# Key-sum path of the linear attention: per-tile accumulation on GpSimd, a ones-matmul over partitions, and the normaliser product and semaphore counts around it

A Trainium2 kernel in raw Bass, reviewed for correctness before it was run.

## The reference

~~~python
import numpy as np
import jax
import jax.numpy as jnp
def _softmax(x, axis=-1):
    return jax.nn.softmax(x, axis=axis)
def _gelu(x):
    return jax.nn.gelu(x, approximate=True)
def _silu(x):
    return jax.nn.silu(x)
def _sigmoid(x):
    return jax.nn.sigmoid(x)
def _layernorm(x, axis=-1, eps=1e-5):
    m = jnp.mean(x, axis=axis, keepdims=True)
    v = jnp.var(x, axis=axis, keepdims=True)
    return (x - m) / jnp.sqrt(v + eps)
def _scatter_add(tgt, idx, src, axis=0):
    return tgt.at[idx].add(src)
def _segment_sum(src, seg, n):
    return jax.ops.segment_sum(src, seg, n)
kernel_name = 'mk_conv_preact_d2_conv_nchw384_34d6cf'
def setup_inputs(seed: int = 0):
    np.random.seed(seed)
    _w = jnp.asarray
    def _rec_inputs():
        import jax
        import jax.numpy as jnp
        _gk = jax.random.key(seed)
        x = -0.0004039 + 1 * jax.random.normal(jax.random.fold_in(_gk, 1), (8, 384, 64, 64), jnp.float32)
        return x
    x = _rec_inputs()
    def _L0_conv_setup():
        import jax, jax.numpy as jnp
        import numpy as np
        THETA = 10000.0
        EMBED_DIM = 384
        NUM_HEADS = 6
        def apply_rope_2d(x):
            B, C, H, W = x.shape
            dim = C // 2
            inv = 1.0 / THETA ** (jnp.arange(0, dim, 2, dtype=x.dtype) / dim)
            fh = jnp.arange(H, dtype=x.dtype)[:, None] * inv[None, :]
            fw = jnp.arange(W, dtype=x.dtype)[:, None] * inv[None, :]
            fh_flat = jnp.broadcast_to(fh[:, None, :], (H, W, dim // 2)).reshape(H * W, dim // 2)
            fw_flat = jnp.broadcast_to(fw[None, :, :], (H, W, dim // 2)).reshape(H * W, dim // 2)
            x_seq = x.reshape(B, C, H * W).transpose(0, 2, 1)
            x_h, x_w = (x_seq[..., :dim], x_seq[..., dim:])
            def apply_rotary(t, f):
                cos = jnp.repeat(jnp.cos(f), 2, axis=-1)
                sin = jnp.repeat(jnp.sin(f), 2, axis=-1)
                t1, t2 = jnp.split(t, 2, axis=-1)
                rot = jnp.concatenate([-t2, t1], axis=-1)
                return t * cos + rot * sin
            x_h = apply_rotary(x_h, fh_flat)
            x_w = apply_rotary(x_w, fw_flat)
            x_out = jnp.concatenate([x_h, x_w], axis=-1)
            return x_out.transpose(0, 2, 1).reshape(B, C, H, W)
        def conv1x1(x, W, b):
            return jnp.einsum('oc,bchw->bohw', W, x) + b[None, :, None, None]
        key = jax.random.key(seed)
        ks = jax.random.split(key, 9)
        B, C, H, W = (8, EMBED_DIM, 64, 64)
        s = 1.0 / np.sqrt(C)
        inp = {'x': jax.random.normal(ks[0], (B, C, H, W), dtype=jnp.float32)}
        for i, name in enumerate(['q', 'k', 'v', 'fc']):
            inp[f'W{name}'] = jax.random.uniform(ks[1 + 2 * i], (C, C), dtype=jnp.float32, minval=-s, maxval=s)
            inp[f'b{name}'] = jax.random.uniform(ks[2 + 2 * i], (C,), dtype=jnp.float32, minval=-s, maxval=s)
        return inp
    _L0_conv_all = _L0_conv_setup()
    _L0_conv_in = {k: v for k, v in _L0_conv_all.items() if k in ('Wq', 'bq', 'Wk', 'bk', 'Wv', 'bv', 'Wfc', 'bfc', )}
    del _L0_conv_all
    def _L1_conv_setup():
        import jax, jax.numpy as jnp
        import numpy as np
        B, DIM, H, W = (2, 384, 256, 256)
        HID = DIM * 1
        P = 8
        key = jax.random.key(seed)
        k0, k1, k2, k3, k4 = jax.random.split(key, 5)
        x = jax.random.normal(k0, (B, DIM, H, W), jnp.float32)
        fft_filter = jax.random.normal(k1, (HID, P, P // 2 + 1), jnp.float32)
        w_in = jax.random.normal(k2, (HID, DIM), jnp.float32) * (1.0 / np.sqrt(DIM))
        w_dw = jax.random.normal(k3, (HID, 1, 3, 3), jnp.float32) * (1.0 / 3.0)
        w_out = jax.random.normal(k4, (DIM, HID // 2), jnp.float32) * (1.0 / np.sqrt(HID // 2))
        return {'x': x, 'fft_filter': fft_filter, 'w_in': w_in, 'w_dw': w_dw, 'w_out': w_out}
    _L1_conv_all = _L1_conv_setup()
    _L1_conv_in = {k: v for k, v in _L1_conv_all.items() if k in ('fft_filter', 'w_in', 'w_dw', 'w_out', )}
    del _L1_conv_all
    return {
        "x": x,
        "L0_conv_Wq": _L0_conv_in["Wq"],
        "L0_conv_bq": _L0_conv_in["bq"],
        "L0_conv_Wk": _L0_conv_in["Wk"],
        "L0_conv_bk": _L0_conv_in["bk"],
        "L0_conv_Wv": _L0_conv_in["Wv"],
        "L0_conv_bv": _L0_conv_in["bv"],
        "L0_conv_Wfc": _L0_conv_in["Wfc"],
        "L0_conv_bfc": _L0_conv_in["bfc"],
        "L1_conv_fft_filter": _L1_conv_in["fft_filter"],
        "L1_conv_w_in": _L1_conv_in["w_in"],
        "L1_conv_w_dw": _L1_conv_in["w_dw"],
        "L1_conv_w_out": _L1_conv_in["w_out"],
    }
def reference(x, L0_conv_Wq, L0_conv_bq, L0_conv_Wk, L0_conv_bk, L0_conv_Wv, L0_conv_bv, L0_conv_Wfc, L0_conv_bfc, L1_conv_fft_filter, L1_conv_w_in, L1_conv_w_dw, L1_conv_w_out):
    import jax
    import jax.numpy as jnp
    def _L0_conv_ref(x, Wq, bq, Wk, bk, Wv, bv, Wfc, bfc):
        import jax, jax.numpy as jnp
        import numpy as np
        THETA = 10000.0
        EMBED_DIM = 384
        NUM_HEADS = 6
        def apply_rope_2d(x):
            B, C, H, W = x.shape
            dim = C // 2
            inv = 1.0 / THETA ** (jnp.arange(0, dim, 2, dtype=x.dtype) / dim)
            fh = jnp.arange(H, dtype=x.dtype)[:, None] * inv[None, :]
            fw = jnp.arange(W, dtype=x.dtype)[:, None] * inv[None, :]
            fh_flat = jnp.broadcast_to(fh[:, None, :], (H, W, dim // 2)).reshape(H * W, dim // 2)
            fw_flat = jnp.broadcast_to(fw[None, :, :], (H, W, dim // 2)).reshape(H * W, dim // 2)
            x_seq = x.reshape(B, C, H * W).transpose(0, 2, 1)
            x_h, x_w = (x_seq[..., :dim], x_seq[..., dim:])
            def apply_rotary(t, f):
                cos = jnp.repeat(jnp.cos(f), 2, axis=-1)
                sin = jnp.repeat(jnp.sin(f), 2, axis=-1)
                t1, t2 = jnp.split(t, 2, axis=-1)
                rot = jnp.concatenate([-t2, t1], axis=-1)
                return t * cos + rot * sin
            x_h = apply_rotary(x_h, fh_flat)
            x_w = apply_rotary(x_w, fw_flat)
            x_out = jnp.concatenate([x_h, x_w], axis=-1)
            return x_out.transpose(0, 2, 1).reshape(B, C, H, W)
        def conv1x1(x, W, b):
            return jnp.einsum('oc,bchw->bohw', W, x) + b[None, :, None, None]
        B, C, H, W = x.shape
        nh = NUM_HEADS
        hd = C // nh
        scale = hd ** (-0.5)
        q = apply_rope_2d(conv1x1(x, Wq, bq))
        k = apply_rope_2d(conv1x1(x, Wk, bk))
        v = conv1x1(x, Wv, bv)
        def to_heads(t):
            return t.reshape(B, nh, hd, H * W).transpose(0, 1, 3, 2)
        q = jax.nn.elu(to_heads(q) * scale) + 1.0
        k = jax.nn.elu(to_heads(k)) + 1.0
        v = to_heads(v)
        kv = jnp.einsum('bhnd,bhne->bhde', k, v)
        k_sum = k.sum(axis=2)
        normalizer = jnp.einsum('bhnd,bhd->bhn', q, k_sum)[..., None]
        out = jnp.einsum('bhnd,bhde->bhne', q, kv) / (normalizer + 1e-06)
        out = out.transpose(0, 1, 3, 2).reshape(B, C, H, W)
        return conv1x1(out, Wfc, bfc)
    def _L1_conv_ref(x, fft_filter, w_in, w_dw, w_out):
        import jax, jax.numpy as jnp
        import numpy as np
        B, DIM, H, W = (2, 384, 256, 256)
        HID = DIM * 1
        P = 8
        b, c, h, w = x.shape
        hid = w_in.shape[0]
        hb, wb = (h // P, w // P)
        t = jnp.einsum('bchw,oc->bohw', x, w_in)
        tp = t.reshape(b, hid, hb, P, wb, P)
        tf = jnp.fft.rfft2(tp, axes=(3, 5))
        tf = tf * fft_filter[None, :, None, :, None, :]
        tp = jnp.fft.irfft2(tf, s=(P, P), axes=(3, 5))
        t = tp.reshape(b, hid, h, w)
        t = jax.lax.conv_general_dilated(t, w_dw, window_strides=(1, 1), padding='SAME', feature_group_count=hid, dimension_numbers=('NCHW', 'OIHW', 'NCHW'))
        x1, x2 = (t[:, :hid // 2], t[:, hid // 2:])
        g = jax.nn.gelu(x1, approximate=False) * x2
        return jnp.einsum('bchw,oc->bohw', g, w_out)
    def _gn(v, G=32, eps=1e-5):
        B_, C_, H_, W_ = v.shape
        g = v.reshape(B_, G, C_ // G, H_, W_)
        m = jnp.mean(g, axis=(2, 3, 4), keepdims=True)
        s = jnp.var(g, axis=(2, 3, 4), keepdims=True)
        return ((g - m) / jnp.sqrt(s + eps)).reshape(v.shape)
    def _ln_c(v, eps=1e-6):
        m = jnp.mean(v, axis=1, keepdims=True)
        s = jnp.var(v, axis=1, keepdims=True)
        return (v - m) / jnp.sqrt(s + eps)
    def _ln_t(v, eps=1e-5):
        m = jnp.mean(v, axis=-1, keepdims=True)
        s = jnp.var(v, axis=-1, keepdims=True)
        return (v - m) / jnp.sqrt(s + eps)
    def _to_tokens(v):
        B_, C_, H_, W_ = v.shape
        return v.reshape(B_, C_, H_ * W_).transpose(0, 2, 1)
    def _from_tokens(t, like):
        B_, C_, H_, W_ = like.shape
        return t.transpose(0, 2, 1).reshape(B_, C_, H_, W_)
    x = x + _L0_conv_ref(_gn(x), L0_conv_Wq, L0_conv_bq, L0_conv_Wk, L0_conv_bk, L0_conv_Wv, L0_conv_bv, L0_conv_Wfc, L0_conv_bfc)
    x = x + _L1_conv_ref(_gn(x), L1_conv_fft_filter, L1_conv_w_in, L1_conv_w_dw, L1_conv_w_out)
    return x
_drawn_inputs = setup_inputs
def setup_inputs(seed=0):
    import zlib
    import numpy as np
    out = dict(_drawn_inputs(seed))
    spreads = {}
    factors = {'L0_conv_Wq': 8.0,
     'L0_conv_bq': 200.0,
     'L0_conv_Wk': 8.0,
     'L0_conv_bk': 200.0,
     'L0_conv_Wv': 8.0,
     'L0_conv_bv': 2.791,
     'L0_conv_Wfc': 2.776}
    for name, (base, spread) in spreads.items():
        noise = np.random.default_rng([zlib.crc32(name.encode()), seed]).standard_normal(out[name].shape)
        drawn = base * np.exp(spread * noise) if base else spread * noise
        out[name] = jnp.asarray(drawn.astype(out[name].dtype))
    for name, factor in factors.items():
        out[name] = (out[name] * factor).astype(out[name].dtype)
    return out
~~~

## The kernel before

This version passed the check below.

Parts that the change does not touch are left out, as marked.

~~~python
import math
import numpy as np
import concourse.bass as bass
from concourse import mybir
from contextlib import ExitStack
B, C, H, W = 8, 384, 64, 64
NTOK = H * W
P = 128
KB = C // P
CHUNK = 512
NCH = NTOK // CHUNK
ROWS = CHUNK // W
TPC = CHUNK // P
NT = NCH * TPC
HEADS, HD = 6, 64
HALF = C // 2
ROT = HALF // 2
GROUP = C // 32
PATCH = 8
HP, WP = H + 2, W + 2
TAPS = 9
PE_TAPS, PE_BLOCKS = 1, 2
PE_LAST = (6, 6)
POOL_TAPS = 6
EARLY = [(1, 0), (2, 0), (1, 1), (3, 0), (2, 1), (4, 0), (3, 1), (5, 0), (4, 1), (5, 1)]
LATE = [(6, 2), (6, 0), (7, 2), (7, 0), (8, 2), (8, 0), (6, 1), (7, 1), (8, 1)]
NE = len(EARLY)
ND = NE + len(LATE)
LAST = [(6, 2), (6, 0), (7, 2), (7, 0), (8, 2), (8, 0), (6, 1), (7, 1), (8, 1)]
ND_IMAGE = (NCH - 1) * ND + len(LAST)
GN_EPS = 1e-5
NORM_EPS = 1e-6
THETA = 10000.0
GBLOCKS = [(k, m) for m in range(KB) for k in range(KB) if abs(k - m) <= 1]
# ... lines 35 to 96 left out
def build_program(nc, x, wqkv_t, bqk, bv, wfc_t, bfc, filt, w_in_t, w_dw, w_out_t,
                  cos_h, sin_h, cs_w, mats, gavg, rowpick, out, images=B):
    fp32, fp32r = mybir.dt.float32, mybir.dt.float32r
    ALU, ACT, AX = mybir.AluOpType, mybir.ActivationFunctionType, mybir.AxisListType
# ... lines 101 to 103 left out
    x1_dram = nc.dram_tensor("x1_scratch", (images, C, NTOK), fp32, kind="Internal").ap()
    x1_v = x1_dram.rearrange("b (k p) (c n) -> b p k c n", p=P, n=CHUNK)
    ctx = ExitStack()
    with ctx:
        def sb(name, shape, dt=fp32):
            return ctx.enter_context(nc.sbuf_tensor(name, shape, dt))
        def sem(name):
            return ctx.enter_context(nc.semaphore(name))
# ... lines 112 to 149 left out
        big = sb("big", [P, KB * HP * WP])
        q_all = big[:, 0:NT * C].rearrange("p (t c) -> p t c", c=C)
        first_x = big[:, 0:KB * NTOK].rearrange("p (c k n) -> p c k n", c=NCH, k=KB)
        filt_img = big[:, :].rearrange("p (k y z) -> p k y z", k=KB, z=WP)
        xr = sb("xr", [P, 2, KB, CHUNK])
        def overlay(*variants):
            made = []
            for variant in variants[:-1]:
                with ExitStack() as inner:
                    made.append([inner.enter_context(nc.sbuf_tensor(n, s, d)) for n, s, d in variant])
            made.append([sb(n, s, d) for n, s, d in variants[-1]])
            return made
        (kbc, mout_hi, mout_lo, qt_hi), (x_hi, x_lo) = overlay(
            [("kbc", [P, C], fp32), ("mout_hi", [P, KB, C], fp32r), ("mout_lo", [P, KB, C], fp32r),
             ("qt_hi", [P, 2, KB, CHUNK], fp32r)],
            [("x_hi", [P, 2, KB, CHUNK], fp32r), ("x_lo", [P, 2, KB, CHUNK], fp32r)])
        (kvfix, kdiag, kv_t), (qt_lo, ), (xa, ) = overlay(
            [("kvfix", [P, KB, P], fp32), ("kdiag", [P, KB, P], fp32), ("kv_t", [P, KB, P], fp32)],
            [("qt_lo", [P, 2, KB, CHUNK], fp32r)],
            [("xa", [P, 2, KB, CHUNK], fp32)])
        (w_raw, ), (qn, proj), (t1, t2, kt), (tb, gb, prod, gel) = overlay(
            [("w_raw", [P, KB, 3 * C], fp32)],
            [("qn", [P, 2, TPC, C], fp32), ("proj", [P, CHUNK], fp32)],
            [("t1", [P, 2, 2, 2, HALF], fp32), ("t2", [P, 2, 2, 2, HALF], fp32), ("kt", [P, 2, C], fp32)],
            [("tb", [P, 2, C], fp32), ("gb", [P, 2, C], fp32), ("prod", [P, 4, CHUNK], fp32),
             ("gel", [P, 2, CHUNK], fp32)])
        wout_raw = w_raw[:, 2, C:3 * C].rearrange("p (a n) -> p a n", a=2)
        vt = sb("vt", [P, 2, KB, P + 1])
        bank = [ctx.enter_context(nc.psum_tensor(f"bank{j}", [P, 512], fp32)) for j in range(8)]
        KVB = 6
        ABANK = ((0, 1, 2), (3, 4, 7))
        DFTB, INVB, OUTB = 2, 3, 4
        ACCB = (6, 7, 5)
        s_init = sem("s_init")
        s_cst = sem("s_cst")
        s_tab = sem("s_tab")
        s_late = sem("s_late")
        s_first = [sem(f"s_first{c}") for c in range(NCH)]
        s_raw = sem("s_raw")
# ... lines 189 to 195 left out
        s_st = [sem(f"s_st{j}") for j in range(2)]
        s_stat = sem("s_stat")
        s_x1s = sem("s_x1s")
        s_nrm = sem("s_nrm")
        s_hi = sem("s_hi")
        s_lo = sem("s_lo")
        s_xfree = sem("s_xfree")
        s_qkv = sem("s_qkv")
        s_rope = sem("s_rope")
        s_add = sem("s_add")
        s_exp = sem("s_exp")
        s_elu = sem("s_elu")
        s_v = sem("s_v")
        s_kv = sem("s_kv")
        s_kd = sem("s_kd")
        s_kp = sem("s_kp")
        s_ka = sem("s_ka")
        s_prod = sem("s_prod")
        s_nd = sem("s_nd")
        s_qn = sem("s_qn")
        s_qnp = sem("s_qnp")
        s_mlo = sem("s_mlo")
        s_tp = sem("s_tp")
        s_qt = sem("s_qt")
        s_ql = sem("s_ql")
        s_out = sem("s_out")
        s_res = sem("s_res")
        s_gs = sem("s_gs")
        s_gp = sem("s_gp")
        s_ga = sem("s_ga")
        s_tm = sem("s_tm")
# ... lines 227 to 239 left out
        s_rest = sem("s_rest")
        s_past = sem("s_past")
        AHEAD = {s_lo: 6, s_xfree: 2, s_rope: 2, s_v: 2, s_kv: 2, s_tp: 6, s_ql: 2, s_qnp: 1, s_res: 6, s_t: 2,
                 s_dft: 2, s_f: 2, s_inv: 2, s_img: 2, s_x1s: 2, s_out: 6, s_elu: 2, s_qn: 1,
                 s_gate: 2, s_gel: 2, s_rest: 2, s_st[0]: 16, s_st[1]: 16}
        def steps(total, body):
            for c in range(total):
                body(c, c // 2, c, c % 2)
        def within(edge, a, b, off=0):
            return edge is None or a <= edge + off < b
        def chunk_of(view, i, c):
            return view[ds(i, 1), :, :, ds(c, 1), :].rearrange("b p k c n -> (b p) k (c n)")
        SPLIT = [(0, HALF, HD ** -0.5), (HALF, 2 * HALF, 1.0), (2 * HALF, 3 * HALF, HD ** -0.5),
                 (3 * HALF, 4 * HALF, 1.0), (4 * HALF, 6 * HALF, 1.0)]
        TG = 2
        NCST = 7
        def slot_of(q):
            return q if q < 4 else q - 3
        def by_patches(ap):
            return ap.rearrange("p (r w s) -> p w r s", r=ROWS, s=16)
        def out_bank(c, m):
            if c == NCH - 1:
                return (ACCB[2], ACCB[0])[m % 2]
            return INVB if c == NCH - 2 and m == 1 else OUTB
        def dw_count(i, c, step, last=False):
            return i * ND_IMAGE + c * ND + ((LAST if last else EARLY + LATE).index(step) + 1)
        block = ctx.enter_context(nc.Block())
        @block.sync
        def _(sp):
            def first_load(c):
                sp.dma_start(first_x[:, c], x_v[0, :, :, c, :]).then_inc(s_first[c], 16)
            sp.dma_start(w_raw[:, :, :], wqkv_t.rearrange("(k p) n -> p k n", p=P)).then_inc(s_raw, 16)
            for c in range(3):
                first_load(c)
            sp.wait_ge(s_split, 1)
            sp.dma_start(w_raw[:, 0, C:3 * C], bqk[0:1, :].to_broadcast([P, 2 * C])).then_inc(s_raw, 16)
            sp.dma_start(w_raw[:, :, 0:C], w_in_t.rearrange("(k p) n -> p k n", p=P)).then_inc(s_raw, 16)
            for dst, src in ((t_mats, mats), (t_gavg, gavg), (t_rowpick, rowpick), (bfc_c, bfc), (wdw, w_dw),
                             (wout_raw, w_out_t)):
# ... lines 279 to 283 left out
            for c in range(2):
                sp.dma_start(xa[:, c], x_v[0, :, :, c, :]).then_inc(s_xa[c], 16)
            for dst, src in ((t_csw, cs_w), (t_cosh, cos_h), (t_sinh, sin_h)):
                sp.dma_start(dst[:], src).then_inc(s_tab, 16)
            sp.dma_start(bv_bc[:], bv[0:1, :].to_broadcast([P, C])).then_inc(s_late, 16)
            sp.dma_start(wfc[:], wfc_t.rearrange("(k p) n -> p k n", p=P)).then_inc(s_late, 16)
            def wait(sem, value):
                sp.wait_ge(sem, value)
                sp.sem_inc(s_past, 1)
            for i in range(images):
# ... lines 294 to 299 left out
                def load_a(c, h, edge, par):
                    wait(s_lo, (i * 16 + c) * 3 + 9)
                    sp.dma_start(xa[:, par], chunk_of(x_v, i, c + 2)).then_inc(s_xa[par], 16)
                    load_next(c + 2, h + 1, par)
                steps(NCH - 2, load_a)
# ... lines 305 to 318 left out
                def load_c(c, h, par):
                    wait(s_lo, (i * 16 + c + NCH) * 3 + 3)
                    wait(s_st[par], (i * 8 + h + 2) * 16)
                    sp.dma_start(xa[:, par], chunk_of(x1_v, i, c)).then_inc(s_xa[par], 16)
                for u in range(2):
                    wait(s_out, (i * 16 + (NCH - 1 + u)) * 3 + 6)
                    load_c(u, 0, u)
                def part_c(c, h, edge, par):
                    if within(edge, 0, NCH, 2):
                        load_c(c + 2, h + 1, par)
                    if edge in (NCH - 2, NCH - 1) and i + 1 < images:
                        wait(s_lo, (i * 16 + c + (NCH + 2)) * 3 + 3)
                        sp.dma_start(xa[:, par], chunk_of(x_v, i + 1, c - (NCH - 2)))\
                            .then_inc(s_xa[par], 16)
# ... lines 333 to 343 left out
        def _(gp):
# ... lines 345 to 347 left out
            for j, (s, n) in enumerate(AHEAD.items()):
                nc.gpsimd.memset(counted[:, j:j + 1], 0.0).then_inc(s, n)
            nc.gpsimd.memset(counted[:, len(AHEAD):], 0.0).then_inc(s_init, 1)
            def low_part(m, k, par, patches=False):
                gp.wait_ge(s_hi, m * 3 + (k + 1))
                dst, src, hi = x_lo[:, par, k], xa[:, par, k], x_hi[:, par, k].bitcast(fp32)
                if patches:
                    dst, hi = (ap.rearrange("p (w r s) -> p w r s", r=ROWS, s=16) for ap in (dst, hi))
                    src = by_patches(src)
                nc.gpsimd.tensor_tensor(dst, src, hi, ALU.subtract).then_inc(s_lo, 1)
            def rotated_sum(T, p2):
                gp.wait_ge(s_rope, T + 3)
                a = t1[:, p2].rearrange("p b s (t f) -> p (b s) t f", t=2)
                b = t2[:, p2].rearrange("p b s (t f) -> p (b s) t f", t=2)
                nc.gpsimd.tensor_tensor(a, a, b[:, :, ::-1, :], ALU.add).then_inc(s_add, 1)
            for k in range(KB):
                low_part(0, k, 0)
            for i in range(images):
                rotated_sum(i * NT, 0)
                def part_a(c, h, edge, par):
                    T = (i * 8 + c) * 4
                    for j in range(TPC):
                        if j < KB and within(edge, 0, NCH, 1):
                            low_part(i * 16 + c + 1, j, 1 - par)
                        if j < TPC - 1 or within(edge, 0, NCH, 1):
                            rotated_sum(T + j + 1, (j + 1) % 2)
                steps(NCH, part_a)
                gp.wait_ge(s_ka, i * 5 + 1)
                gp.sem_inc(s_past, 1)
                def times_ksum(c, par):
                    n = i * 8 + c
                    gp.wait_ge(s_tp, n * 3 + 3)
                    nc.gpsimd.tensor_tensor(qn[:, par], q_all[:, ds(c * 4, 4), :],
                                            kbc[:, :].unsqueeze(1).to_broadcast([P, TPC, C]), ALU.mult)\
                        .then_inc(s_prod, 1)
                gp.wait_ge(s_tp, i * NCH * 3 + 3)
                nc.gpsimd.tensor_tensor(qn[:, 0, 0:TG], q_all[:, 0:TG, :],
                                        kbc[:, :].unsqueeze(1).to_broadcast([P, TG, C]), ALU.mult).then_inc(s_prod, 1)
                def part_b(c, h, edge, par):
                    n = i * 8 + c
                    gp.wait_ge(s_nd, n * 3 + 3)
                    gp.sem_inc(s_past, 1)
                    nc.gpsimd.tensor_tensor(qn[:, par, 0:TG].rearrange("p t (h d) -> p (t h) d", d=HD),
                                            q_all[:, ds(c * 4, TG), :].rearrange("p t (h d) -> p (t h) d", d=HD),
# ... lines 392 to 395 left out
                    if c > 0:
                        gp.wait_ge(s_xr[1 - par], (i * 12 + 5 + (c - 1) // 2) * 16)
                        gp.wait_ge(s_proj, i * (NCH - 1) + c)
                        nc.gpsimd.tensor_tensor(xr[:, 1 - par, 2], xr[:, 1 - par, 2], proj[:, :], ALU.add).then_inc(s_sum, 1)
                steps(NCH, part_b)
                gp.wait_ge(s_qn, i * NCH + (NCH + 1))
                gp.sem_inc(s_past, 1)
                gp.wait_ge(s_qnp, i * NCH + (NCH + 1))
                gp.sem_inc(s_past, 1)
                nc.gpsimd.memset(filt_img[:, :, 0:HP:HP - 1, :], 0.0)
                nc.gpsimd.memset(filt_img[:, :, 1:HP - 1, 0:WP:WP - 1], 0.0).then_inc(s_brd, 1)
                gp.wait_ge(s_lo, (i * 16 + NCH + 1) * 3 + 6)
                gp.sem_inc(s_past, 1)
                def add_product(c, q):
                    n = i * 8 + c
                    gp.wait_ge(s_tap, n * POOL_TAPS + (q + 1))
                    if q > 1:
                        gp.wait_ge(s_padd, n * (POOL_TAPS - 1) + (q - 1))
                    nc.gpsimd.tensor_tensor(prod[:, 0], prod[:, 0], prod[:, slot_of(q)], ALU.add).then_inc(s_padd, 1)
                def gated_rest(c):
                    n = i * 8 + c
                    gp.wait_ge(s_rnd, n * 2 + 1)
                    nc.gpsimd.tensor_tensor(g_half[:, :], gel[:, 1], g_top[:, :].bitcast(fp32), ALU.subtract).then_inc(s_rest, 1)
                    gp.wait_ge(s_rnd, n * 2 + 2)
                    nc.gpsimd.tensor_tensor(g_lo[:, :], gel[:, 0], g_hi[:, :].bitcast(fp32), ALU.subtract).then_inc(s_rest, 1)
                def part_c(c, h, edge, par):
                    if within(edge, 0, NCH, -1):
# ... lines 423 to 433 left out
        def _(act):
            act.wait_ge(s_init, 1)
            def normalise(loads, par):
                act.wait_ge(s_xa[par], loads * 16)
                for k in range(KB):
                    nc.scalar.activation(xa[:, par, k], xa[:, par, k], ACT.Identity, bias=shift[:, 1, k:k + 1],
                                         scale=rstd[:, 1, k:k + 1]).then_inc(s_nrm, 1)
            def high_part(m, par, patches=False):
                act.wait_ge(s_xfree, m + 1)
                for k in range(KB):
# ... lines 444 to 448 left out
            def tile_a(T, p2):
                act.wait_ge(s_add, T + 1)
                nc.scalar.activation(t2[:, p2], t1[:, p2], ACT.Exp).then_inc(s_exp, 1)
                act.wait_ge(s_qkv, T * 3 + 3)
                act.wait_ge(s_kv, T + 1)
                nc.scalar.activation(vt[:, p2, :, 0:P], bank[ABANK[p2][2]][:, 0:C].rearrange("p (k n) -> p k n", k=KB),
                                     ACT.Copy).then_inc(s_v, 1)
                act.wait_ge(s_exp, T * 2 + 1)
                nc.scalar.activation(t1[:, p2], t1[:, p2], ACT.Relu).then_inc(s_exp, 1)
            def group_root(f):
                act.wait_ge(s_gs, f * 11 + 5)
# ... lines 460 to 462 left out
            for i in range(images):
                tile_a(i * NT, 0)
                def part_a(c, h, edge, par):
                    T = (i * 8 + c) * 4
# ... lines 467 to 471 left out
                steps(NCH, part_a)
                act.wait_ge(s_kp, i * 5 + 1)
                nc.scalar.activation(kbc[:, :], bank[0][:, 0:C], ACT.Copy).then_inc(s_ka, 1)
                act.wait_ge(s_kp, i * 5 + 2)
                nc.scalar.activation(kv_t[:, :, :], bank[1][:, 0:C].rearrange("p (k n) -> p k n", k=KB), ACT.Copy)\
                    .then_inc(s_ka, 1)
                for j in range(KB):
                    act.wait_ge(s_kp, i * 5 + 3 + j)
                    nc.scalar.activation(mout_hi[:, j], bank[2 + j][:, 0:C], ACT.Copy).then_inc(s_ka, 1)
                def part_b(c, h, edge, par):
                    n = i * 8 + c
# ... lines 483 to 493 left out
                def copy_t(T, p2):
                    act.wait_ge(s_tm, T + 1)
                    act.wait_ge(s_dft, T + 1)
                    nc.scalar.activation(tb[:, p2], bank[p2][:, 0:C], ACT.Copy).then_inc(s_t, 1)
                def copy_img(T, c, j):
                    act.wait_ge(s_inv, T + 3)
# ... lines 500 to 502 left out
                def gelu(c, last):
                    n = i * 8 + c
                    act.wait_ge(s_rest, n * 2 + 2)
                    act.wait_ge(s_dw, dw_count(i, c, (8, 2), last))
                    nc.scalar.activation(gel[HD:P, 1], bank[ACCB[2]][0:HD, :], ACT.Gelu).then_inc(s_gel, 1)
                    act.wait_ge(s_dw, dw_count(i, c, (8, 0), last))
                    nc.scalar.activation(gel[:, 0], bank[ACCB[0]][:, :], ACT.Gelu).then_inc(s_gel, 1)
                def round_gated(c):
                    n = i * 8 + c
                    act.wait_ge(s_out, (i * 16 + c) * 3 + 3 * (NCH + 2))
                    act.wait_ge(s_gate, n * 2 + 3)
                    nc.scalar.activation(g_top[HD:P, :], gel[HD:P, 1], ACT.Copy)
                    nc.scalar.activation(gel[0:HD, 1].bitcast(fp32r), gel[HD:P, 1], ACT.Copy).then_inc(s_rnd, 1)
                    act.wait_ge(s_gate, n * 2 + 4)
                    nc.scalar.activation(g_hi[:, :], gel[:, 0], ACT.Copy).then_inc(s_rnd, 1)
                def product(c, q, first=False):
                    n = i * 8 + c
                    if q == 0:
# ... lines 521 to 533 left out
                def part_c(c, h, edge, par):
                    T = (i * 8 + c) * 4
# ... lines 536 to 570 left out
        def _(dve):
# ... lines 572 to 642 left out
            def normalise(s, loads, par):
                dve.wait_ge(s_xa[par], loads * 16)
                for k in range(KB):
                    nc.vector.tensor_scalar(xa[:, par, k], xa[:, par, k], gmean[:, s, k:k + 1],
                                            rstd[:, s, k:k + 1], ALU.subtract, ALU.mult).then_inc(s_nrm, 1)
            def rope(T, tile, p2):
                wide = [P, 2, ROT, 2]
                dve.wait_ge(s_elu, T + 1)
                tabs = [(t_cosh[:, ds(tile, 1), :].rearrange("p a f -> p (a f)"),
                         t_sinh[:, ds(tile, 1), :].rearrange("p a f -> p (a f)")),
                        (t_csw[:, 0, :], t_csw[:, 1, :])]
                for b in range(2):
                    dve.wait_ge(s_qkv, T * 3 + (b + 1))
                    src = bank[ABANK[p2][b]][:, 0:C].rearrange("p (s f r) -> p s f r", s=2, r=2)
                    for dst, tab in zip((t1, t2), tabs[b]):
                        ins = nc.vector.tensor_tensor(dst[:, p2, b].rearrange("p s (f r) -> p s f r", r=2), src,
                                                      tab.unsqueeze(1).unsqueeze(3).to_broadcast(wide), ALU.mult)
                ins.then_inc(s_rope, 1)
            def elu(T, tile, p2):
                dve.wait_ge(s_exp, T * 2 + 2)
                dve.wait_ge(s_kv, T + 1)
                qdst = q_all[:, ds(tile, 1), :].rearrange("p a (b f) -> p (a b) f", b=2)
                for s, dst in enumerate((qdst, kt[:, p2].rearrange("p (b f) -> p b f", b=2))):
                    ins = nc.vector.scalar_tensor_tensor(dst, t2[:, p2, :, s], 1.0, t1[:, p2, :, s], ALU.min, ALU.add)
                ins.then_inc(s_elu, 1)
            normalise(0, 1, 0)
            convolution_constants()
            dve.wait_ge(s_tab, 48)
            rope(0, 0, 0)
            for i in range(images):
                def part_a(c, h, edge, par):
                    T = (i * 8 + c) * 4
                    if within(edge, 0, NCH, 1):
                        normalise(0, i * 8 + 1 + h + par, 1 - par)
                    for j in range(TPC):
                        if j > 0:
                            if j == 1:
                                dve.wait_ge(s_xr[par], (i * 12 + 1 + h) * 16)
                            ins = nc.vector.bn_stats(bn_x[:, j - 1, ds(c, 1), :].rearrange("p c s -> p (c s)"), xr[:, par, j - 1])
                            if j == KB:
                                ins.then_inc(s_stat, 1)
                        if j < TPC - 1 or within(edge, 0, NCH, 1):
                            rope(T + j + 1, c * 4 + (j + 1), (j + 1) % 2)
                        elu(T + j, c * 4 + j, j % 2)
                steps(NCH, part_a)
                kvp = bank[KVB][:, 0:KB * (P + 1)].rearrange("p (k n) -> p k n", k=KB)
                dve.wait_ge(s_kv, i * NT + (NT + 2))
                nc.vector.tensor_copy(ksum[:, :], kvp[:, :, P]).then_inc(s_kd, 1)
                dve.wait_ge(s_lo, (i * 16 + NCH) * 3 + 6)
                dve.wait_ge(s_kd, i * 5 + 1)
                for j in range(KB):
                    ins = nc.vector.tensor_scalar(kdiag[:, j], ident, ksum[:, j:j + 1], None, ALU.mult)
                ins.then_inc(s_kd, 1)
                dve.wait_ge(s_late, 32)
                for j in range(KB):
                    ins = nc.vector.scalar_tensor_tensor(kvfix[:, j], bv_bc[:, j * P:(j + 1) * P], ksum[:, j:j + 1],
                                                         kvp[:, j, 0:P], ALU.mult, ALU.add)
                ins.then_inc(s_kd, 1)
                dve.wait_ge(s_kd, i * 5 + 3)
                nc.vector.tensor_tensor(kvfix[:, :, :], kvfix[:, :, :], headmask.unsqueeze(1).to_broadcast([P, KB, P]),
                                        ALU.mult).then_inc(s_kd, 1)
                def denominators(c, par):
                    n = i * 8 + c
                    by_head = qn[:, par].rearrange("p t (h d) -> p (t h) d", d=HD)
                    dve.wait_ge(s_prod, n + 1)
                    dve.wait_ge(s_qn, n + 1)
                    dve.wait_ge(s_qnp, n + 1)
                    nc.vector.tensor_reduce(nrm[:, :], by_head, AX.X, ALU.add).then_inc(s_nd, 1)
                    dve.wait_ge(s_nd, n * 3 + 1)
                    nc.vector.tensor_scalar(nrm[:, :], nrm[:, :], NORM_EPS, None, ALU.add).then_inc(s_nd, 1)
                    dve.wait_ge(s_nd, n * 3 + 2)
                    nc.vector.reciprocal(nrm[:, :], nrm[:, :]).then_inc(s_nd, 1)
                def divide_q(c, par):
                    n = i * 8 + c
                    by_head = qn[:, par].rearrange("p t (h d) -> p (t h) d", d=HD)
                    dve.wait_ge(s_nd, n * 3 + 3)
                    nc.vector.tensor_tensor(by_head[:, TG * HEADS:],
                                            q_all[:, ds(c * 4 + TG, TPC - TG), :].rearrange("p t (h d) -> p (t h) d", d=HD),
                                            nrm[:, TG * HEADS:].unsqueeze(2).to_broadcast([P, (TPC - TG) * HEADS, HD]),
                                            ALU.mult).then_inc(s_qn, 1)
                def low_q(c, par, blocks=range(KB)):
                    for j in blocks:
                        dve.wait_ge(s_qt, (i * 8 + c) * 3 + (j + 1))
                        nc.vector.tensor_tensor(qt_lo[:, par, j], bank[(par + j) % 2][:, :], qt_hi[:, par, j].bitcast(fp32),
                                                ALU.subtract).then_inc(s_ql, 1)
                def residual(r, loads, par, bias, blocks=(0, 1, 2)):
                    dve.wait_ge(s_xr[par], loads * 16)
                    for m in blocks:
                        dve.wait_ge(s_out, r * 3 + (m + 7))
                        ps = bank[2 + 3 * par + m if bias else out_bank(r - i * 16 - NCH, m)][:, :]
                        if bias:
                            ins = nc.vector.scalar_tensor_tensor(xr[:, par, m], ps, bfc_c[:, m:m + 1], xr[:, par, m],
                                                                 ALU.add, ALU.add)
                        else:
                            ins = nc.vector.tensor_tensor(xr[:, par, m], ps, xr[:, par, m], ALU.add)
                        ins.then_inc(s_res, KB - m if m == blocks[-1] and len(blocks) > 1 else 1)
                dve.wait_ge(s_ka, i * 5 + 1)
                dve.wait_ge(s_elu, i * NT + (NT + 2))
                nc.vector.tensor_tensor(qn[:, 0, TG:TPC], q_all[:, TG:TPC, :],
                                        kbc[:, :].unsqueeze(1).to_broadcast([P, TPC - TG, C]), ALU.mult).then_inc(s_kd, 1)
                dve.wait_ge(s_kd, i * 5 + 5)
                denominators(0, 0)
                divide_q(0, 0)
                for j in range(KB):
                    dve.wait_ge(s_ka, i * 5 + 3 + j)
                    nc.vector.tensor_tensor(mout_lo[:, j], bank[2 + j][:, 0:C], mout_hi[:, j].bitcast(fp32), ALU.subtract)\
                        .then_inc(s_mlo, 1)
                low_q(0, 0, (0, 1))
                def part_b(c, h, edge, par):
                    r, more = (i * 16 + c) * 3, c + 1 < NCH
                    if more:
                        denominators(c + 1, 1 - par)
                        divide_q(c + 1, 1 - par)
                    if c < NCH:
                        low_q(c, par, (2,))
# ... lines 758 to 775 left out
                def times_filter(T, p2):
                    dve.wait_ge(s_dft, T + 3)
                    dve.wait_ge(s_inv, T + 1)
                    nc.vector.tensor_tensor(gb[:, p2], bank[DFTB][:, 0:C], fsel[:, :], ALU.mult).then_inc(s_f, 1)
                ORDER = [(dy, dx) for dy in (-1, 0, 1) for dx in (-1, 0, 1)]
                def tap(c, q, k, last=False):
                    n = i * 8 + c
                    dy, dx = ORDER[q]
# ... lines 784 to 797 left out
                def gate_narrow(c, last):
                    n = i * 8 + c
                    dve.wait_ge(s_dw, dw_count(i, c, (8, 2), last))
                    dve.wait_ge(s_gel, n * 2 + 3)
                    nc.vector.tensor_tensor(gel[HD:P, 1], gel[HD:P, 1], bank[ACCB[2]][HD:P, :], ALU.mult).then_inc(s_gate, 1)
                def gate_wide(c, last):
                    n = i * 8 + c
                    dve.wait_ge(s_dw, dw_count(i, c, (8, 1), last))
                    dve.wait_ge(s_gel, n * 2 + 4)
                    nc.vector.tensor_tensor(gel[:, 0], gel[:, 0], bank[ACCB[1]][:, :], ALU.mult).then_inc(s_gate, 1)
                normalise(1, i * 8 + 5, 0)
                for k in range(KB):
                    dve.wait_ge(s_hi, (i * 16 + NCH) * 3 + (k + 1))
                    nc.vector.tensor_tensor(x_lo[:, 0, k].rearrange("p (w r s) -> p w r s", r=ROWS, s=16), by_patches(xa[:, 0, k]),
                                            x_hi[:, 0, k].bitcast(fp32).rearrange("p (w r s) -> p w r s", r=ROWS, s=16),
                                            ALU.subtract).then_inc(s_lo, 1)
                normalise(1, i * 8 + 5, 1)
                dve.wait_ge(s_brd, i + 1)
                def part_c(c, h, edge, par):
                    T = (i * 8 + c) * 4
# ... lines 818 to 885 left out
        def _(pe):
            pe.wait_ge(s_init, 1)
            pe.wait_ge(s_cst, NCST * 16)
            nc.tensor.matmul(bank[6][:, 0:C], sel, fsel[:, :], start=True, stop=True).then_inc(s_filter, 1)
            def keep_warm(n, free):
                for _ in range(n):
                    nc.tensor.matmul(bank[free][:, :], win_hi[:, 0, 0:P], w_hi[:, 0, 0:CHUNK], start=True, stop=True)
# ... lines 893 to 904 left out
            pe.wait_ge(s_split, 2)
            def split_product(dst, hi, lo, whi, wlo, m=None, first=True):
                for k in range(KB):
                    if m is not None:
# ... lines 909 to 911 left out
                for k in range(KB):
                    if m is not None:
                        pe.wait_ge(s_lo, m * 3 + (k + 7))
                    ins = nc.tensor.matmul(dst, lo(k), whi(k), start=False, stop=(k == KB - 1))
                return ins
            def project(T, m, par, j, blocks=range(3)):
# ... lines 918 to 921 left out
                for b in blocks:
# ... lines 923 to 929 left out
                    ins.then_inc(s_qkv, 1)
            def add_kv(T, j, first=False, last=False, frees=False):
                pe.wait_ge(s_elu, T + 3)
                pe.wait_ge(s_v, T + 3)
                p2 = j % 2
# ... lines 935 to 942 left out
            for i in range(images):
                def part_a(c, h, edge, par):
                    T = (i * 8 + c) * 4
                    first = edge == 0
                    m = i * 16 + c
                    project(T + 2, m, par, 2)
                    if first:
                        pe.wait_ge(s_res, i * 48 + 6)
                    add_kv(T, 0, first=first)
                    project(T + 3, m, par, 3)
                    add_kv(T + 1, 1, frees=True)
                    if within(edge, 0, NCH, 1):
                        project(T + 4, m + 1, 1 - par, 0)
                    if edge == NCH - 1:
                        keep_warm(4, 5)
                    add_kv(T + 2, 2)
                    if within(edge, 0, NCH, 1):
                        project(T + 5, m + 1, 1 - par, 1)
                    if edge == NCH - 1:
                        keep_warm(6, 5)
                    add_kv(T + 3, 3, last=(edge == NCH - 1))
                steps(NCH, part_a)
                keep_warm(4, 5)
                pe.wait_ge(s_kd, i * 5 + 2)
                nc.tensor.matmul(bank[0][:, 0:C], ones_r[:, :].bitcast(fp32), kdiag[:, :, :], start=True, stop=True).then_inc(s_kp, 1)
                keep_warm(2, 5)
                pe.wait_ge(s_kd, i * 5 + 4)
                for j in range(KB):
                    ins = nc.tensor.transpose(bank[1][:, j * P:(j + 1) * P], kvfix[:, j], ident)
                ins.then_inc(s_kp, 1)
                pe.wait_ge(s_ka, i * 5 + 2)
                pe.wait_ge(s_late, 32)
                for j in range(KB):
                    nc.tensor.matmul(bank[2 + j][:, 0:C], kv_t[:, j], wfc[:, j], start=True, stop=True).then_inc(s_kp, 1)
                def transpose_q(c, par, blocks=range(KB)):
                    n = i * 8 + c
                    pe.wait_ge(s_qn, n + 2)
                    pe.wait_ge(s_qnp, n + 2)
                    for j in blocks:
                        pe.wait_ge(s_ql, n * 3 + (j + 1))
                        for u in range(TPC):
                            ins = nc.tensor.transpose(bank[(par + j) % 2][:, u * P:(u + 1) * P],
                                                      qn[:, par, u, j * P:(j + 1) * P], ident)
                        ins.then_inc(s_tp, 1)
                keep_warm(10, 5)
                transpose_q(0, 0)
                pe.wait_ge(s_ka, i * 5 + 5)
                pe.wait_ge(s_mlo, i * 3 + 3)
                pe.sem_inc(s_past, 1)
                def out_high(c, par, m):
                    r, n = (i * 16 + c) * 3, i * 8 + c
                    if m < 2 or c < 2:
                        pe.wait_ge(s_res, r + ((1, 3, 3)[m] if c >= 2 else m + 1))
                    else:
                        pe.wait_ge(s_proj, i * (NCH - 1) + (c - 1))
# ... lines 998 to 1028 left out
                def t_tile(T, m, par, j):
# ... lines 1030 to 1032 left out
                    split_product(bank[p2][:, 0:C], lambda k: x_hi[:, par, k, pix], lambda k: x_lo[:, par, k, pix],
                                  lambda k: win_hi[:, k], lambda k: win_lo[:, k], m if j == 0 else None).then_inc(s_tm, 1)
                def dft_tile(T, j):
                    p2 = j % 2
                    pe.wait_ge(s_t, T + 3)
                    pe.wait_ge(s_f, T + 2)
                    nc.tensor.matmul(bank[DFTB][:, 0:C], phi, tb[:, p2], start=True, stop=True).then_inc(s_dft, 1)
                def inverse_tile(T, j, frees=False):
                    p2 = j % 2
                    pe.wait_ge(s_f, T + 3)
# ... lines 1043 to 1049 left out
                def out_block(c, m):
                    pe.wait_ge(s_rest, (i * 8 + c) * 2 + 4)
                    pe.wait_ge(s_res, (i * 16 + c + NCH) * 3 + (m + 6 if c < NCH - 2 else 5 + max(m, 1)))
                    dst = bank[out_bank(c, m)][:, :]
                    cols = slice(m * P, (m + 1) * P)
# ... lines 1055 to 1057 left out
                    nc.tensor.matmul(dst, wout_hi[:, 1, cols], g_half[:, :], start=False, stop=False)
                    nc.tensor.matmul(dst, wout_lo[:, 1, cols], g_half[:, :], start=False, stop=True).then_inc(s_out, 1)
                def taps(c, k, n_taps=PE_TAPS):
                    n = i * 8 + c
# ... lines 1062 to 1071 left out
                def part_c(c, h, edge, par):
                    T = (i * 8 + c) * 4
# ... lines 1074 to 1077 left out
                    if edge == NCH:
                        pe.wait_ge(s_img, (i + 1) * NT + 2)
                        pe.wait_ge(s_f, (i + 1) * NT + 2)
                        pe.wait_ge(s_t, (i + 1) * NT + 2)
                        if i + 1 < images:
                            project((i + 1) * NT, (i + 1) * 16, 0, 0)
# ... lines 1084 to 1120 left out
def kernel(x, L0_conv_Wq, L0_conv_bq, L0_conv_Wk, L0_conv_bk, L0_conv_Wv, L0_conv_bv, L0_conv_Wfc, L0_conv_bfc,
# ... lines 1122 to 1147 left out
    aps = {k: nc.dram_tensor(k, v.shape, mybir.dt.from_np(v.dtype), kind="ExternalInput").ap() for k, v in arrays.items()}
    out = nc.dram_tensor("out", (images, C, NTOK), mybir.dt.float32, kind="ExternalOutput").ap()
# ... lines 1150 to 1153 left out
~~~

## The change

The broadcast sum of the keys, needed for the attention normaliser, no longer waits for the whole K·V accumulation. GpSimd adds each finished `kt` tile into a new `kacc` tile during part A. TensorE then sums `kacc` and the last `kt` tile over the partitions with two accumulating ones-matmuls, placed before the last `add_kv`. The `kdiag` step disappears, and VectorE forms its half of the normaliser product straight from `bank[0]`. The `s_kd` steps are renumbered so that each image still makes five.

~~~diff
--- before.py
+++ after.py
@@ -162,16 +162,17 @@
         (kbc, mout_hi, mout_lo, qt_hi), (x_hi, x_lo) = overlay(
             [("kbc", [P, C], fp32), ("mout_hi", [P, KB, C], fp32r), ("mout_lo", [P, KB, C], fp32r),
              ("qt_hi", [P, 2, KB, CHUNK], fp32r)],
             [("x_hi", [P, 2, KB, CHUNK], fp32r), ("x_lo", [P, 2, KB, CHUNK], fp32r)])
-        (kvfix, kdiag, kv_t), (qt_lo, ), (xa, ) = overlay(
-            [("kvfix", [P, KB, P], fp32), ("kdiag", [P, KB, P], fp32), ("kv_t", [P, KB, P], fp32)],
+        (kvfix, kv_t), (qt_lo, ), (xa, ) = overlay(
+            [("kvfix", [P, KB, P], fp32), ("kv_t", [P, KB, P], fp32)],
             [("qt_lo", [P, 2, KB, CHUNK], fp32r)],
             [("xa", [P, 2, KB, CHUNK], fp32)])
-        (w_raw, ), (qn, proj), (t1, t2, kt), (tb, gb, prod, gel) = overlay(
+        (w_raw, ), (qn, proj), (t1, t2, kt, kacc), (tb, gb, prod, gel) = overlay(
             [("w_raw", [P, KB, 3 * C], fp32)],
             [("qn", [P, 2, TPC, C], fp32), ("proj", [P, CHUNK], fp32)],
-            [("t1", [P, 2, 2, 2, HALF], fp32), ("t2", [P, 2, 2, 2, HALF], fp32), ("kt", [P, 2, C], fp32)],
+            [("t1", [P, 2, 2, 2, HALF], fp32), ("t2", [P, 2, 2, 2, HALF], fp32), ("kt", [P, 2, C], fp32),
+             ("kacc", [P, C], fp32)],
             [("tb", [P, 2, C], fp32), ("gb", [P, 2, C], fp32), ("prod", [P, 4, CHUNK], fp32),
              ("gel", [P, 2, CHUNK], fp32)])
         wout_raw = w_raw[:, 2, C:3 * C].rearrange("p (a n) -> p a n", a=2)
         vt = sb("vt", [P, 2, KB, P + 1])
@@ -207,8 +208,9 @@
         s_elu = sem("s_elu")
         s_v = sem("s_v")
         s_kv = sem("s_kv")
         s_kd = sem("s_kd")
+        s_kacc = sem("s_kacc")
         s_kp = sem("s_kp")
         s_ka = sem("s_ka")
         s_prod = sem("s_prod")
         s_nd = sem("s_nd")
@@ -251,8 +253,9 @@
             return view[ds(i, 1), :, :, ds(c, 1), :].rearrange("b p k c n -> (b p) k (c n)")
         SPLIT = [(0, HALF, HD ** -0.5), (HALF, 2 * HALF, 1.0), (2 * HALF, 3 * HALF, HD ** -0.5),
                  (3 * HALF, 4 * HALF, 1.0), (4 * HALF, 6 * HALF, 1.0)]
         TG = 2
+        KADDS = NT - 2
         NCST = 7
         def slot_of(q):
             return q if q < 4 else q - 3
         def by_patches(ap):
@@ -359,8 +362,13 @@
                 gp.wait_ge(s_rope, T + 3)
                 a = t1[:, p2].rearrange("p b s (t f) -> p (b s) t f", t=2)
                 b = t2[:, p2].rearrange("p b s (t f) -> p (b s) t f", t=2)
                 nc.gpsimd.tensor_tensor(a, a, b[:, :, ::-1, :], ALU.add).then_inc(s_add, 1)
+            def add_keys(i, t):
+                gp.wait_ge(s_elu, i * NT + t + 3)
+                if t > 1:
+                    gp.wait_ge(s_kacc, i * KADDS + t - 1)
+                nc.gpsimd.tensor_tensor(kacc[:, :], kt[:, 0] if t == 1 else kacc[:, :], kt[:, t % 2], ALU.add).then_inc(s_kacc, 1)
             for k in range(KB):
                 low_part(0, k, 0)
             for i in range(images):
                 rotated_sum(i * NT, 0)
@@ -370,8 +378,10 @@
                         if j < KB and within(edge, 0, NCH, 1):
                             low_part(i * 16 + c + 1, j, 1 - par)
                         if j < TPC - 1 or within(edge, 0, NCH, 1):
                             rotated_sum(T + j + 1, (j + 1) % 2)
+                        if 1 <= c * TPC + j <= KADDS:
+                            add_keys(i, c * TPC + j)
                 steps(NCH, part_a)
                 gp.wait_ge(s_ka, i * 5 + 1)
                 gp.sem_inc(s_past, 1)
                 def times_ksum(c, par):
@@ -660,8 +670,10 @@
                 ins.then_inc(s_rope, 1)
             def elu(T, tile, p2):
                 dve.wait_ge(s_exp, T * 2 + 2)
                 dve.wait_ge(s_kv, T + 1)
+                if T % NT >= 2:
+                    dve.wait_ge(s_kacc, T // NT * KADDS + max(T % NT - 2, 1))
                 qdst = q_all[:, ds(tile, 1), :].rearrange("p a (b f) -> p (a b) f", b=2)
                 for s, dst in enumerate((qdst, kt[:, p2].rearrange("p (b f) -> p b f", b=2))):
                     ins = nc.vector.scalar_tensor_tensor(dst, t2[:, p2, :, s], 1.0, t1[:, p2, :, s], ALU.min, ALU.add)
                 ins.then_inc(s_elu, 1)
@@ -684,22 +696,22 @@
                         if j < TPC - 1 or within(edge, 0, NCH, 1):
                             rope(T + j + 1, c * 4 + (j + 1), (j + 1) % 2)
                         elu(T + j, c * 4 + j, j % 2)
                 steps(NCH, part_a)
+                dve.wait_ge(s_lo, (i * 16 + NCH) * 3 + 6)
+                dve.wait_ge(s_ka, i * 5 + 1)
+                nc.vector.tensor_tensor(qn[:, 0, TG:TPC], q_all[:, TG:TPC, :],
+                                        bank[0][:, 0:C].unsqueeze(1).to_broadcast([P, TPC - TG, C]), ALU.mult).then_inc(s_kd, 1)
                 kvp = bank[KVB][:, 0:KB * (P + 1)].rearrange("p (k n) -> p k n", k=KB)
                 dve.wait_ge(s_kv, i * NT + (NT + 2))
-                nc.vector.tensor_copy(ksum[:, :], kvp[:, :, P]).then_inc(s_kd, 1)
-                dve.wait_ge(s_lo, (i * 16 + NCH) * 3 + 6)
-                dve.wait_ge(s_kd, i * 5 + 1)
-                for j in range(KB):
-                    ins = nc.vector.tensor_scalar(kdiag[:, j], ident, ksum[:, j:j + 1], None, ALU.mult)
-                ins.then_inc(s_kd, 1)
+                nc.vector.tensor_copy(ksum[:, :], kvp[:, :, P]).then_inc(s_kd, 2)
                 dve.wait_ge(s_late, 32)
+                dve.wait_ge(s_kd, i * 5 + 3)
                 for j in range(KB):
                     ins = nc.vector.scalar_tensor_tensor(kvfix[:, j], bv_bc[:, j * P:(j + 1) * P], ksum[:, j:j + 1],
                                                          kvp[:, j, 0:P], ALU.mult, ALU.add)
                 ins.then_inc(s_kd, 1)
-                dve.wait_ge(s_kd, i * 5 + 3)
+                dve.wait_ge(s_kd, i * 5 + 4)
                 nc.vector.tensor_tensor(kvfix[:, :, :], kvfix[:, :, :], headmask.unsqueeze(1).to_broadcast([P, KB, P]),
                                         ALU.mult).then_inc(s_kd, 1)
                 def denominators(c, par):
                     n = i * 8 + c
@@ -735,12 +747,8 @@
                                                                  ALU.add, ALU.add)
                         else:
                             ins = nc.vector.tensor_tensor(xr[:, par, m], ps, xr[:, par, m], ALU.add)
                         ins.then_inc(s_res, KB - m if m == blocks[-1] and len(blocks) > 1 else 1)
-                dve.wait_ge(s_ka, i * 5 + 1)
-                dve.wait_ge(s_elu, i * NT + (NT + 2))
-                nc.vector.tensor_tensor(qn[:, 0, TG:TPC], q_all[:, TG:TPC, :],
-                                        kbc[:, :].unsqueeze(1).to_broadcast([P, TPC - TG, C]), ALU.mult).then_inc(s_kd, 1)
                 dve.wait_ge(s_kd, i * 5 + 5)
                 denominators(0, 0)
                 divide_q(0, 0)
                 for j in range(KB):
@@ -959,15 +967,18 @@
                     if within(edge, 0, NCH, 1):
                         project(T + 5, m + 1, 1 - par, 1)
                     if edge == NCH - 1:
                         keep_warm(6, 5)
+                    if edge == NCH - 1:
+                        pe.wait_ge(s_kacc, (i + 1) * KADDS)
+                        nc.tensor.matmul(bank[0][:, 0:C], ones_r[:, :].bitcast(fp32), kacc[:, :], start=True, stop=False)
+                        pe.wait_ge(s_elu, T + 6)
+                        nc.tensor.matmul(bank[0][:, 0:C], ones_r[:, :].bitcast(fp32), kt[:, 1], start=False, stop=True)\
+                            .then_inc(s_kp, 1)
                     add_kv(T + 3, 3, last=(edge == NCH - 1))
                 steps(NCH, part_a)
-                keep_warm(4, 5)
-                pe.wait_ge(s_kd, i * 5 + 2)
-                nc.tensor.matmul(bank[0][:, 0:C], ones_r[:, :].bitcast(fp32), kdiag[:, :, :], start=True, stop=True).then_inc(s_kp, 1)
-                keep_warm(2, 5)
-                pe.wait_ge(s_kd, i * 5 + 4)
+                keep_warm(6, 5)
+                pe.wait_ge(s_kd, i * 5 + 5)
                 for j in range(KB):
                     ins = nc.tensor.transpose(bank[1][:, j * P:(j + 1) * P], kvfix[:, j], ident)
                 ins.then_inc(s_kp, 1)
                 pe.wait_ge(s_ka, i * 5 + 2)
~~~

## The check

The check is the build for the chip, then a run in the instruction-level simulator with its race detector on. The run must end, and the outputs must be finite and agree with the reference within bounds. The ways it can end:

A. it passes
B. a data race: two accesses to the same memory (SBUF, PSUM or DRAM) that nothing orders, a PSUM bank conflict among them
C. a semaphore race: a wait that different increments can meet, or an increment or clear that is not ordered with a wait and can change what the wait sees
D. deadlock or hang: instructions wait on each other for ever, whether the build finds the cycle, the simulator stops, or the run times out
E. NaN or inf turns up in an output or on the way
F. wrong values: finite, but they differ from the reference by more than the check allows
G. a read of memory that was never written or still holds another tile's data, or an access out of bounds
H. the build refuses the kernel: no space, an operand or instruction that the hardware rules do not allow, or a check of the builder such as low-precision accumulation
I. the chip stops the program with an error

## The review, before the run

**Coverage of the sum.** `add_keys` runs for t = 1..30. The add at t=1 takes `kt[:, 0]` + `kt[:, 1]`, and t = 2..30 add `kt[:, t % 2]`. Tile 31 is `kt[:, 1]`, added by the second matmul (`start=False, stop=True`). Each of the 32 tiles counts once. Columns are channels in `kt` order, which the old `kdiag` broadcast also produced. All operands are fp32.

**`s_elu` and `s_kacc` counts.** `s_elu` starts at 2, so `elu` of tile t leaves i·32+t+3, exactly what `add_keys` waits for. PE's `T + 6` with T = i·32+28 is i·32+34, which is tile 31. `s_kacc` starts at 0 and gains 30 per image, so `(i + 1) * KADDS` means every add is done. All its increments come from GpSimd in order.

**Reuse of `kt`.** `elu(t)` overwrites the slot read by `add_keys(t-2)`.
- It waits for `max(T % NT - 2, 1)`: 1 for t=2 and t=3 (both slots read by the first add), 2 for t=4, 29 for t=31.
- Tiles 0 and 1 of the next image are covered by the chain `s_kacc` → PE → `s_kp` → ACT → `s_ka` → DVE. PE's extra read of `kt[:, 1]` also precedes `add_kv(31)`, which `s_kv` covers.

**Deadlock.** GpSimd order is `rotated_sum(t+1)`, `add_keys(t)`; DVE order is `rope(t+1)`, `elu(t)`.
- `elu(t)` needs `rotated_sum(t)`, already behind `add_keys(t-2)`, and `add_kv(t-2)`, which follows `project(t)`.
- `project(T+4)` needs `low_part(c+1, 2)`, which now follows `add_keys(T+1)`. That needs `project(T+1)`, `project(T+2)` and `add_kv(T-1)`, all earlier on PE.
- At the end, DVE waits for `s_ka` 1, which needs only `elu` and adds that are already issued. No cycle appears.

**Overlay of `kacc`.** The variant is 1536+1536+768+384 = 4224 words, below the last variant's 4608, so space does not grow. `kacc` sits at 3840..4224, over `gel`, and clear of `qn`, `proj` and `w_raw`.
- In image i, `gel` is written after `s_kp`.
- In the next image, the first add waits for an `elu` that follows DVE's last residual. That residual follows `s_out`, and so `s_rest` and the last `gel` reads.

**Earlier `s_ka` 1.** It can now fire before `add_kv(31)` ends.
- `kbc` lands in `x_hi[:, 0]`, whose projections precede it on PE.
- `qn[:, 0]` covers words 0..1536, exactly `t1`. The removed `s_elu` wait survives through PE's wait for `T + 6`.
- `add_kv(31)` reads `kt[:, 1]` and `vt`, which neither touches.

**`bank[0]`.** Its last earlier reader, `rope(30)`, precedes `elu(30)`, on which both `add_kv(30)` and the adds depend. ACT copies first, and DVE reads after `s_ka`, so the two do not collide. PE rewrites it in `transpose_q`, after `s_kd` 5. The group is closed with no other start in that bank. One PSUM input to a VectorE operation is allowed, as the Trainium skill's "PSUM — Partial Sum Buffer" states.

**`s_kd`.** The increments 1, +2, +1, +1 give 1, 3, 4, 5. The waits for 3, 4 and 5 match the ksum copy, the bias fix and the mask. All come from DVE in order.

**`kv_t` moved** to words 384..768 of the `xa` region. `low_q` overwrites it only after `s_qt`, behind PE's output-matrix matmuls. The `s_lo` wait still precedes the `kvfix` writes.

**GpSimd read-after-write on `kacc`** has its own `s_kacc` wait, and the first add writes before any read.

The least-trusted place is the `kacc`/`gel` overlap across the image boundary, because part C's DVE schedule is not shown in full.

A 89%, B 4%, C 1%, D 2%, E 0.5%, F 2%, G 0.5%, H 1%, I 0%.

Forecast: A

## The result

The version passed the check.

## An earlier try

An earlier version of this change failed with a data race:

~~~text
PsumBankConflict: PSUM bank conflict (core 0): Activation READ(bank0) and the earlier DVE READ(bank0) both use PSUM bank 0, partitions 0-31, and nothing orders them: the earlier instruction is DVE instruction #329 and engine Activation is only synchronized with DVE instructions through #328. Two engines may not access one 2048-byte PSUM bank within the same 32-partition quadrant at the same time, reads included and whether or not their bytes overlap (here partitions 0-127 on DVE and 0-127 on Activation): the bank is one single-ported RAM per partition and the hardware does not arbitrate. On trn2 the NEFF runs to completion and NRT reports TRAINIUM_NC_ERROR_TYPE_PSUM_COLLISION (NRT_EXEC_COMPLETED_WITH_ERR, code 1004), a colliding read can return corrupted data and a colliding Activation or DVE write is mostly dropped; measured for every pairing of a PE write, an Activation read or write and a DVE read or write in one block, clean across quadrants and across banks. Order the two with a semaphore wait, or put them on different banks. (neuron-cc's scheduler fences such pairs, in a pass concourse does not run; Tile serializes the accesses to each PSUM bank.)
[cut]
~~~

From that version to this one:

~~~diff
--- before.py
+++ after.py
@@ -692,19 +692,19 @@
                                 dve.wait_ge(s_xr[par], (i * 12 + 1 + h) * 16)
                             ins = nc.vector.bn_stats(bn_x[:, j - 1, ds(c, 1), :].rearrange("p c s -> p (c s)"), xr[:, par, j - 1])
                             if j == KB:
                                 ins.then_inc(s_stat, 1)
                         if j < TPC - 1 or within(edge, 0, NCH, 1):
                             rope(T + j + 1, c * 4 + (j + 1), (j + 1) % 2)
                         elu(T + j, c * 4 + j, j % 2)
                 steps(NCH, part_a)
                 dve.wait_ge(s_lo, (i * 16 + NCH) * 3 + 6)
-                dve.wait_ge(s_kp, i * 5 + 1)
+                dve.wait_ge(s_ka, i * 5 + 1)
                 nc.vector.tensor_tensor(qn[:, 0, TG:TPC], q_all[:, TG:TPC, :],
                                         bank[0][:, 0:C].unsqueeze(1).to_broadcast([P, TPC - TG, C]), ALU.mult).then_inc(s_kd, 1)
                 kvp = bank[KVB][:, 0:KB * (P + 1)].rearrange("p (k n) -> p k n", k=KB)
                 dve.wait_ge(s_kv, i * NT + (NT + 2))
                 nc.vector.tensor_copy(ksum[:, :], kvp[:, :, P]).then_inc(s_kd, 2)
                 dve.wait_ge(s_late, 32)
                 dve.wait_ge(s_kd, i * 5 + 3)
                 for j in range(KB):
                     ins = nc.vector.scalar_tensor_tensor(kvfix[:, j], bv_bc[:, j * P:(j + 1) * P], ksum[:, j:j + 1],
~~~

## Which parts matter

Each of these was run through the same check:

- the change without its part at lines 363 to 374 (from `for k in range(KB):`) of the kernel before: deadlocked ("DeadlockException: Deadlock detected! / simulate(): machine quiescent with 21 timeline(s) still parked — deadlock: /   core 0 I-11411: parked on SemWait { wait: SyncWait { sync_type: semaphore, id: 138, ant_name: Some("s_kacc"), wait_mode: sem_ge_imm, wait_value: Some(1), wait_reg: None }, receive_overhead_ns: 7 }")

## Why

**`bank[0]` has two readers on different engines.** TensorE closes the key sum in `bank[0]` with `start=False, stop=True` and `.then_inc(s_kp, 1)`. ScalarE then copies the bank to `kbc`, and VectorE now multiplies straight from `bank[0][:, 0:C]`. What orders the two reads is `dve.wait_ge(s_ka, i * 5 + 1)`, because `s_ka` rises when the ScalarE copy completes.

The earlier try decides this place. It waited with `dve.wait_ge(s_kp, i * 5 + 1)`, which frees both readers at once. The tool reported Activation READ(bank0) against the earlier DVE READ(bank0), with nothing to order them. The only change from that version to this one is that wait.

**Other uses of `bank[0]`.** Before the new matmuls, `rope(30)` reads the bank. The adds up to 30 wait through `s_elu` for `elu(30)`, which lies behind `s_exp`, `s_add` and `s_rope`. TensorE waits for `(i + 1) * KADDS`, so that read is over. After the product, TensorE waits for `s_kd` 5 before its transposes.

**`kt` has a new reader.** GpSimd reads slot `t % 2`, and VectorE refills it two tiles later. The guard is `dve.wait_ge(s_kacc, T // NT * KADDS + max(T % NT - 2, 1))`. The first add reads both slots, so the floor of 1 matters. Without it tile 2 would wait for 0 and could overwrite `kt[:, 0]` while GpSimd reads it (not run).

The run without the adds shows that this wait is live. VectorE's tile 2 is trip c=0, j=2. The add it needs is GpSimd's at c=0, j=1, after `rotated_sum` of tile 2. With that add gone nothing raises `s_kacc`, and the run parks on it at value 1. TensorE's wait in image 0 is for 30 and GpSimd's own waits went with the adds, so the value 1 is VectorE's.

With the adds present the order has no cycle. `add_keys(1)` needs `elu(1)`, which stands one trip before `elu(2)` on VectorE.

**The sum is complete.** The adds for t = 1 to 30 take in tiles 0 to 30, since t=1 starts from `kt[:, 0]`. The second matmul adds tile 31 after `pe.wait_ge(s_elu, T + 6)`. That value is i·32 + 34, the count `elu(31)` leaves. A bound of 29 adds would lose a tile (not run).

**`s_kd` still gives five per image.** The product adds 1, the `ksum` copy 2, the bias fix 1 and the mask 1. The wait for 3 now stands before the bias fix, which reads `ksum` as a pointer scalar. Left in its old place it would leave that same-engine read with no wait (not run). TensorE's wait became 5, so it still follows the mask.

**Overlays.** `kacc` holds words 3840 to 4224 of its region, inside the longest variant's 4608 and over `gel`. `gel` in the same image is written after TensorE has read `kacc`. Across images the order runs through the residuals and `s_out`. The early product writes words 768 to 1536, which are `t1[:, 1]`. Its last reader, `elu(31)`, is covered because `s_ka` follows `s_kp`, which follows TensorE's wait for `T + 6`.

**Not settled.** No run isolates the `kacc`/`gel` overlap, the floor of 1 or the `s_kd` renumbering. These rest on reading the code and on the whole version passing. Whether the change saves time is not shown.

## On a chip

The collision found in the earlier try is a real chip error: by the tool message and the PSUM page, the run completes with code 1004 and colliding reads can return wrong data. The order that avoids it is a semaphore wait in the code, so it should not depend on timing. Nothing shown compares the numbers with a chip or measures the speed there.

## The review in hindsight

The forecast was right. The deciding step was "ACT copies first, and DVE reads after `s_ka`, so the two do not collide", which is exactly where the earlier try broke. The review asked for an order between two reads of one bank, not only between a write and a read.

The `kt` paragraph also holds. It worked out the wait values for tiles 2, 3, 4 and 31, and the run without the adds parked on the first of them.

One small weakness is the choice of least-trusted place. It named the `kacc`/`gel` overlap, while the shared read of `bank[0]` hung on a single semaphore name. The review gave that only one sentence and did not say what waiting on `s_kp` would have done. The `s_kd` paragraph checked the totals and matched each wait to its step, but did not point out that the wait for 3 had to move ahead of the bias fix because of `ksum`.

## What to carry to other kernels

When a second engine starts to read a PSUM bank directly, order it against every other reader as well as the writer. A wait on the producer's semaphore frees both readers at once, and on trn2 two reads of one bank and quadrant by different engines collide when they overlap in time. When a buffer gains a reader on another engine, find the wait that holds back its next writer and work out that wait's value for the first few trips. Check also that every new wait has an increment that stands early enough in its own engine's order.
